# A change to a kernel

A Trainium2 kernel in raw Bass. Each change is traced through the code before it is run; then its result is given, and at the end why.

## The inputs

From the reference program:

~~~python
kernel_name = 'mk_cond_seq_d2_seqx_r4_13ce27'
~~~

The reference program's inputs, by name, type and shape:

~~~text
x: float32 [16, 256, 256]
cond_1024: float32 [16, 256]
mask_BxSxSx11_ik0: int32 [16, 256, 256, 11]
L0_cond_W_self: float32 [256, 512]
L0_cond_b_self: float32 [256]
L0_cond_w_bias: float32 [11]
L0_cond_b_bias: float32 []
L0_cond_Wq: float32 [2, 256, 256]
L0_cond_bq: float32 [2, 256]
L0_cond_Wk: float32 [2, 256, 256]
L0_cond_bk: float32 [2, 256]
L0_cond_Wout: float32 [2, 16, 16, 256]
L0_cond_bout: float32 [2, 256]
L1_cond_mat_qkv_w: float32 [768, 256]
L1_cond_q_bias: float32 [256]
L1_cond_v_bias: float32 [256]
L1_cond_scale_mul: float32 [1, 16, 1, 1]
L1_cond_proj_w: float32 [256, 256]
L1_cond_proj_b: float32 [256]
L1_cond_ada_w: float32 [1536, 256]
L1_cond_ada_b: float32 [1536]
L1_cond_fc1_w: float32 [1024, 256]
L1_cond_fc1_b: float32 [1024]
L1_cond_fc2_w: float32 [256, 1024]
L1_cond_fc2_b: float32 [256]
~~~

## The kernel

This version passes the check below. Parts that the changes do not touch are left out, as marked.

~~~python
from contextlib import ExitStack
import concourse.bass as bass
from concourse import mybir
from concourse.alu_op_type import AluOpType as ALU
F32 = mybir.dt.float32
BF16 = mybir.dt.bfloat16
F32R = mybir.dt.float32r
I32 = mybir.dt.int32
ACT = mybir.ActivationFunctionType
AX_X = mybir.AxisListType.X
P = 128
B, N, F = 16, 256, 256
T = N // P
C2 = F // P
H, HD = 16, 16
HT = P // HD
M, L = 20, 11
# ... lines 18 to 26 left out
SLOT = 16
NSLOT = 3
KROWS = NSLOT * SLOT
HH = T * 2 * H
E2 = T * 2 * M
HALF = P // 2
Q_PARTS = (0, 0, 1)
K_PARTS = (0, 1, 0)
def ge(eng, sem, value):
    if not isinstance(value, int) or value > 0:
        eng.wait_ge(sem, value)
# ... lines 38 to 51 left out
def build(nc, t):
    with ExitStack() as top:
        def alloc(scope, name, shape, dt=F32):
            return scope.enter_context(nc.sbuf_tensor(name, shape, dt))
        def sems(scope, *names):
            return [scope.enter_context(nc.semaphore(n)) for n in names]
        ps = top.enter_context(nc.psum_tensor("ps", [P, 8, 512], F32))
        x_res = alloc(top, "x_res", [P, B * T, F])
        ident = alloc(top, "ident", [P, P])
        ident_b = alloc(top, "ident_b", [P, P], BF16)
        neg_half = alloc(top, "neg_half", [P, 2 * T])
        ln_eps = alloc(top, "ln_eps", [P, 2 * T])
        zero = alloc(top, "zero", [P, 1])
        head_of_row = alloc(top, "head_of_row", [P, HT])
        w_qkv = alloc(top, "w_qkv", [P, C2, 3 * F])
        w_proj = alloc(top, "w_proj", [P, C2, F])
# ... lines 68 to 70 left out
        w1_low = alloc(top, "w1_low", [P, C2 * DFF], F32R)
        w2_low = alloc(top, "w2_low", [P, DFF * C2], F32R)
        ada = alloc(top, "ada", [P, 6 * C2, B])
        bias_qk = alloc(top, "bias_qk", [P, 2 * F])
        b_v = alloc(top, "b_v", [P, C2])
        b_proj = alloc(top, "b_proj", [P, C2])
# ... lines 77 to 83 stand in the diff
        early = top.enter_context(ExitStack())
        stats = alloc(early, "stats", [P, T, 6])
        mean_var = alloc(early, "mean_var", [P, T, 2])
        var_eps = alloc(early, "var_eps", [P, T])
        rstd = alloc(early, "rstd", [P, T])
        x_hat = alloc(early, "x_hat", [P, T, F])
        x1T = alloc(early, "x1T", [P, 2, C2, N])
        qk = alloc(early, "qk", [P, T, 2 * F])
        squares = alloc(early, "squares", [P, T, 2 * F])
        sum_sq = alloc(early, "sum_sq", [P, HH])
        minus_half = alloc(early, "minus_half", [P, HH])
        root = [alloc(early, f"root{i}", [P, HH]) for i in range(2)]
# ... lines 96 to 102 stand in the diff
        parts = part_pairs[:].rearrange("p (a w s n) -> p a w s n", a=2, w=2, s=2)
        ones_r = alloc(early, "ones_r", [P, H * N // P])
        ada_in, = sems(top, "ada_in")
        xT_in, adj_in = (sems(top, f"{n}_even", f"{n}_odd") for n in ("xT_in", "adj_in"))
        with ExitStack() as graph:
# ... lines 108 to 118 left out
            v_blocks = alloc(graph, "v_blocks", [G4, 2, H // 2, 64])
# ... lines 120 to 124 left out
            with ExitStack() as setup:
# ... lines 126 to 138 left out
                (consts_set, first_in, kv_in, small_in, exp_made, sig_made, silu_made, cond_mm,
                 cond_out, sum20_mm, nz_made, cond20_made, feat20_mm, feat20_made, kv_mm, kv_out,
                 chain, clamped, place_clamped, place_exp, v_rows_mm, v_rows_out) = sems(
# ... lines 142 to 150 left out
                def _(sp):
# ... lines 152 to 169 left out
                        sp.dma_start(dst[:], src).then_inc(late_weights, 16)
                    for v in range(V_TILES):
                        sp.wait_ge(v_rows_out, v + 1)
# ... lines 173 to 179 stand in the diff
                    nc.gpsimd.memset(head_of_row[:], 1.0).then_inc(chain, 1)
                    nc.gpsimd.memset(ones[:], 1.0).then_inc(consts_set, 1)
                    nc.gpsimd.memset(neg_half[:], -0.5).then_inc(consts_set, 1)
                    nc.gpsimd.memset(ones_sq[:], 1.0).then_inc(ones_sq_set, 1)
                    nc.gpsimd.memset(ln_eps[:], LN_EPS).then_inc(consts_set, 1)
                    nc.gpsimd.memset(zero[:], 0.0).then_inc(consts_set, 1)
                    nc.gpsimd.memset(three_halves[:], 1.5).then_inc(chain, 1)
                    pool.wait_ge(chain, 3)
                    nc.gpsimd.affine_select(out=ident[:], in_=ident[:], compare_op=ALU.not_equal, fill=1.0, base=0,
                                            pattern=[[-1, P]], channel_multiplier=1).then_inc(consts_set, 1)
                    nc.gpsimd.affine_select(out=head_of_row[:], in_=head_of_row[:], compare_op=ALU.is_ge, fill=0.0,
                                            base=0, pattern=[[-HD, HT]], channel_multiplier=1).then_inc(chain, 1)
                    pool.wait_ge(chain, 4)
                    nc.gpsimd.affine_select(out=head_of_row[:], in_=head_of_row[:], compare_op=ALU.is_ge, fill=0.0,
                                            base=HD - 1, pattern=[[HD, HT]], channel_multiplier=-1).then_inc(consts_set, 1)
# ... lines 195 to 201 stand in the diff
                        act.dma_start(dst[:], src).then_inc(small_in, 16)
                    for dst, src in ((b_k, t["b_k"]), (b_q, t["b_q"]), (b_out, t["b_out"])):
                        act.dma_start(dst[:], src).then_inc(small_in, 16)
                    act.dma_start(w_label[:], t["w_label"].partition_broadcast(P)).then_inc(small_in, 16)
# ... lines 206 to 218 stand in the diff
                    nc.scalar.activation(place_offset[:], place_offset[:], ACT.Exp).then_inc(place_exp, 1)
                    for v in range(V_TILES):
                        act.wait_ge(v_rows_mm, v + 1)
                        nc.scalar.activation(v_rows[0:v_count(v), v, :], ps[0:v_count(v), 5 + v, :], ACT.Copy).then_inc(v_rows_out, 1)
                    for c in range(2 * C2):
                        act.wait_ge(kv_mm, c + 1)
                        nc.scalar.activation(k_all[:, c, :], ps[:, K_BANKS[c], 0:B * M], ACT.Identity,
                                             bias=b_k[:, c // C2, c % C2:c % C2 + 1]).then_inc(kv_out, 1)
                @block.vector
# ... lines 228 to 234 stand in the diff
                    nc.vector.tensor_scalar(place_offset[:], place_offset[:], MAX_SCALE_MUL, None, ALU.min).then_inc(place_clamped, 1)
                    dve.wait_ge(exp_made, 1)
                    nc.vector.tensor_scalar(sig[:], exp_neg[:], 1.0, None, ALU.add).then_inc(sig_made, 1)
# ... lines 238 to 240 left out
                    nc.vector.tensor_tensor(silu[:], condT[:], sig[:], ALU.mult).then_inc(silu_made, 1)
# ... lines 242 to 247 left out
                    for k in range(C2):
                        nc.vector.tensor_tensor(cond20[:, k, :].rearrange("p (b m) -> p b m", m=M),
                                                nz20[:].rearrange("p (b m) -> p b m", m=M),
                                                q_cond[:, k, :].unsqueeze(2).broadcast_to([P, B, M]), ALU.mult).then_inc(cond20_made, 1)
                    dve.wait_ge(cond20_made, C2)
                    dve.wait_ge(feat20_mm, 1)
                    for k in range(C2):
                        nc.vector.scalar_tensor_tensor(out=feat20[:, k, :], in0=ps[:, 2 + k, 0:B * M], scalar=b_self[:, k:k + 1],
                                                       in1=cond20[:, k, :], op0=ALU.add, op1=ALU.add).then_inc(feat20_made, 1)
                    dve.wait_ge(place_exp, 1)
                    nc.vector.tensor_scalar(place_offset[:], place_offset[:], -2.0 / 3.0, None, ALU.mult).then_inc(place_exp, 1)
                @block.tensor
                def _(pe):
# ... lines 261 to 266 left out
                    pe.wait_ge(consts_set, 7)
# ... lines 268 to 289 left out
            g = dict(
# ... lines 291 to 298 left out
                row_head=row_head, parts=parts)
        attention = top.enter_context(ExitStack())
        g.update(zero=zero, w_fc1=w_fc1, w_fc2=w_fc2, w1_low=w1_low, w2_low=w2_low, b_fc1=b_fc1, b_fc2=b_fc2)
# ... lines 302 to 325 left out
    for tt in range(T):
        nc.vector.bn_stats(stats[:, tt, :], x_res[:, bass.ds(b * T + tt, 1), :].rearrange("p a f -> p (a f)")).then_inc(stats_made, 1)
def norm_moments(nc, stats, mean_var, mv_made):
    for tt in range(T):
        nc.vector.bn_aggr(mean_var[:, tt, :], stats[:, tt, :]).then_inc(mv_made, 1)
def norm_root(pool, nc, b, mean_var, g, var_eps, rstd, mv_made, eps_made, rstd_made):
    pool.wait_ge(mv_made, T * (b + 1))
    nc.gpsimd.tensor_tensor(var_eps[:], mean_var[:, :, 1], g["ln_eps"][:, 0:T], ALU.add).then_inc(eps_made, 1)
    pool.wait_ge(eps_made, b + 1)
    nc.gpsimd.tensor_tensor(rstd[:], var_eps[:], g["neg_half"][:, 0:T], ALU.pow).then_inc(rstd_made, 1)
def stages(nc, scope, early, attention, t, alloc, sems, ps, g, graph_buffers):
    x_res, ident, head_of_row = g["x_res"], g["ident"], g["head_of_row"]
# ... lines 338 to 343 left out
    ident_b, ones_r, ones_sq = g["ident_b"], g["ones_r"], g["ones_sq"]
    w_qkv, w_proj, bias_qk = g["w_qkv"], g["w_proj"], g["bias_qk"]
    b_v, b_proj, head_scale = g["b_v"], g["b_proj"], g["head_scale"]
    place_offset, row_head, parts = g["place_offset"], g["row_head"], g["parts"]
# ... lines 348 to 358 left out
        "aff_mm", "aff_out", "edge_max", "shifted", "weight_exp", "sum_made", "rec_made", "norm_made", "wT_mm", "wT_out",
        "mix_mm", "mixT_made", "out_mm", "x_made", "ada_mm", "ada_out")
# ... lines 361 to 373 stand in the diff
    o_tok = alloc(attention, "o_tok", [P, T, F])
    oT = alloc(attention, "oT", [P, C2, N])
    projT = alloc(attention, "projT", [P, C2, N])
    b_gated = alloc(attention, "b_gated", [P, C2, B])
    w1_high = alloc(attention, "w1_high", [P, C2 * DFF], F32R)
    attention.close()
    early.close()
# ... lines 381 to 416 left out
        "x2_low", "fc1_mm", "gelu_made", "h_high", "h_low", "fc2_first", "fc2_mm", "gated_dve", "gated_act", "back_mm",
        "result_made", "w1_split", "w2_split", "b2_made")
# ... lines 419 to 432 stand in the diff
        return x[:, h * N:(h + 1) * N]
    def xt_bank(n, k):
# ... lines 435 to 437 left out
    def feat_at(b):
        return x_res[:, bass.ds(b * T, T), :]
# ... lines 440 to 455 stand in the diff
            ge(sp, mix_mm, b - 1)
            rows = v_dram[bass.ds(b * M, M), :].rearrange("m (g h d) -> m g h d", g=H // 2, d=HD)
            for h in range(4):
                sp.dma_start(v_blocks[h * M:(h + 1) * M, par, :, h * HD:(h + 1) * HD], rows[:, :, h, :]).then_inc(v_in[par], 16)
# ... lines 460 to 463 left out
        def graph_turn(f, b, c, par):
            if f is not None and not (isinstance(f, int) and f == 0):
# ... lines 466 to 472 left out
            if isinstance(f, int) and f == 0:
# ... lines 474 to 476 left out
            if b is not None:
# ... lines 478 to 480 left out
                if isinstance(b, int) and b == 0:
                    sp.wait_ge(g["v_stored"], 16 * V_TILES)
# ... lines 483 to 493 stand in the diff
                sp.dma_start(parts_dram[w, :, 0], parts[:, par, w, 0].bitcast(F32)).then_inc(parts_out, 16)
        def put_low(n, par):
            for w in range(2):
                sp.wait_ge(rest_made, 2 * n + w + 1)
                sp.dma_start(parts_dram[w, :, 1], parts[:, par, w, 1].bitcast(F32)).then_inc(low_out, 16)
        def fetch(stack, par, slot, w, part):
            for c in range(C2):
                at = HALF * c + slot * SLOT
                sp.dma_start(stack[at:at + SLOT, par].bitcast(F32), parts_dram[w, :, part, :, c * N:(c + 1) * N].rearrange("h d n -> d h n")
                             ).then_inc(stack_in, 16)
        def get_high(n, par):
            sp.wait_ge(parts_out, 2 * 16 * (n + 1))
            ge(sp, st_mm, n * 8 - 8)
            for slot in range(NSLOT):
                if Q_PARTS[slot] == 0:
                    fetch(q_stack, par, slot, 0, 0)
                if K_PARTS[slot] == 0:
                    fetch(k_stack, par, slot, 1, 0)
        def get_low(n, par):
            sp.wait_ge(low_out, 2 * 16 * (n + 1))
# ... lines 514 to 525 stand in the diff
                put_low(f, par)
        sp.wait_ge(x_made, B - 2)
        sp.dma_start(x_in[:, 1], t["x"][(B - 1) * N:B * N, :].rearrange("(t p) f -> p t f", p=P)).then_inc(x_arrived[1], 16)
# ... lines 529 to 532 left out
        for c in range(C2):
            at = HALF * c + KROWS
            sp.dma_start(k_stack[at:at + 1].bitcast(F32).rearrange("o a h n -> o (a h n)").rearrange("o (p e) -> o p e", p=P),
                         ones_r[:]).then_inc(key_ones_in, 16)
        turns(turn, sp, 4, first=1, last=B + 2)
# ... lines 538 to 541 left out
        for par in range(2):
            sp.wait_ge(stored[par], 16 * (B // 2))
    @block.gpsimd
    def _(pool):
# ... lines 546 to 550 left out
        def normalise(b, par, d):
            pool.wait_ge(rec_made, 2 * b + d + 1)
            nc.gpsimd.tensor_tensor(scores[:, par, d], scores[:, par, d], inverse[:, d].unsqueeze(3).broadcast_to([P, T, H, M]),
                                    ALU.mult).then_inc(norm_made, 1)
        def graph_turn(f, b, c, par):
            if b is not None:
                shift(b, 1 - par, 0)
            if f is not None:
                ge(pool, aff_mm, 2 * (f - 1))
                for k in range(2 * C2):
                    nc.gpsimd.tensor_tensor(k_blocks[:, par, k], k_all[:, k, bass.ds(f * M, M)].unsqueeze(1).broadcast_to([P, HT, M]),
                                            own, ALU.mult).then_inc(kb_made, 1)
# ... lines 563 to 579 left out
        def roots(f):
# ... lines 581 to 585 left out
            nc.gpsimd.tensor_tensor(by[:, :, 0, :], by[:, :, 0, :], head_scale[:].unsqueeze(1).broadcast_to([P, T, H]),
                                    ALU.mult).then_inc(root_step, 1)
        def blocks_of_pairs(f, par):
            pool.wait_ge(high_made, 2 * (f + 1))
            ge(pool, s_mm, GROUPS * (f - 1))
            keys = parts[:, par, 1, 0, :].rearrange("p (k n) -> p k n", k=C2)
            thirds = keys[:, :, 0:N - 1].rearrange("p k (g e) -> p k g e", e=3)
            sums = key_sums.rearrange("p (k g) -> p k g", k=C2)
            nc.gpsimd.tensor_tensor(sums[:, :, 0:KP - 1], thirds[:, :, :, 0], thirds[:, :, :, 1], ALU.add).then_inc(pairs_made, 1)
            nc.gpsimd.tensor_tensor(sums[:, :, KP - 1], keys[:, :, N - 2], keys[:, :, N - 1], ALU.add).then_inc(pairs_made, 1)
            nc.gpsimd.tensor_copy(q_short[:, par, :], parts[:, par, 0, 0, :]).then_inc(short_made, 1)
            pool.wait_ge(pairs_made, 4 * f + 2)
            nc.gpsimd.tensor_tensor(sums[:, :, 0:KP - 1], sums[:, :, 0:KP - 1], thirds[:, :, :, 2], ALU.add).then_inc(pairs_made, 1)
# ... lines 599 to 606 stand in the diff
                norm_root(pool, nc, ahead, mean_var, g, var_eps, rstd, mv_made, eps_made, rstd_made)
            if f is not None:
                if not isinstance(f, int) or f >= ROOTS_ON_VECTOR:
                    roots(f)
                blocks_of_pairs(f, par)
            if isinstance(c, int) and c == B - 2:
# ... lines 613 to 615 left out
            if isinstance(c, int) and c == B - 1:
                pool.wait_ge(parts_out, 2 * 16 * B)
                pool.wait_ge(low_out, 2 * 16 * B)
                pool.wait_ge(s_mm, GROUPS * B)
                pool.wait_ge(x2_low, C2)
                split(w_fc2, w2_high, w2_low, w2_split)
        def ffn_root(n):
            pool.wait_ge(mv_made_f, TT * (n + 1))
            nc.gpsimd.tensor_tensor(var_eps_f[:], mean_var_f[:, :, 1], g["ln_eps"][:], ALU.add).then_inc(eps_made_f, 1)
            pool.wait_ge(eps_made_f, n + 1)
            nc.gpsimd.tensor_tensor(rstd_f[:], var_eps_f[:], g["neg_half"][:], ALU.pow).then_inc(rstd_made_f, 1)
        def split(w, high, low, made):
            whole = w[:].rearrange("p k n -> p (k n)")
            for c in range(CHUNKS):
                at = slice(c * 2 * N, (c + 1) * 2 * N)
                nc.gpsimd.tensor_copy(high[:, at], whole[:, at]).then_inc(made, 1)
                pool.wait_ge(made, 2 * c + 1)
                nc.gpsimd.tensor_tensor(low[:, at], whole[:, at], high[:, at], ALU.subtract).then_inc(made, 1)
# ... lines 634 to 641 left out
        pool.wait_ge(st_mm, 8 * B)
# ... lines 643 to 652 left out
    def _(act):
# ... lines 654 to 656 left out
        def take_queries(f, par, d):
            act.wait_ge(q_mm, 2 * f + d + 1)
            for k in range(C2):
                nc.scalar.activation(qT[:, par, d, k, :], halves(ps, 2 + d)[:, k, :], ACT.Identity,
                                     bias=b_q[:, d, k:k + 1], scale=float(HD) ** -0.5).then_inc(q_out, 1)
# ... lines 662 to 695 left out
        def shift_scale(n, par, bank=SIDE):
            act.wait_ge(xt_mm, n + 1)
            ge(act, v_mm, n - 1)
            for k in range(C2):
                nc.scalar.activation(x1T[:, par, k, :], halves(ps, bank)[:, k, :], ACT.Identity,
                                     bias=ada[:, 4 * C2 + k, bass.ds(n, 1)],
# ... lines 702 to 706 left out
        def take_v(b, par):
            act.wait_ge(v_mm, b + 1)
            ge(act, pv_mm, 4 * (b - 1))
            if isinstance(b, int):
# ... lines 711 to 721 stand in the diff
            nc.scalar.activation(probsT[:, s % 4, :], ps[:, COLS:COLS + 2, :].rearrange("p a n -> p (a n)"),
                                 ACT.Exp).then_inc(exp_made, 1)
        def take_sums(c, i):
            act.wait_ge(pv_mm, 4 * c + 2 * i + 2)
            ge(act, otok_mm, c)
            nc.scalar.activation(o_sumsT[:, i, :], ps[:, PV_BANK, :], ACT.Copy).then_inc(os_out, 1)
        def add_bias_v(d):
            act.wait_ge(ot_mm, d + 1)
            ge(act, proj_mm, d)
            for k in range(C2):
                nc.scalar.activation(oT[:, k, :], halves(ps, SIDE)[:, k, :], ACT.Identity, bias=b_v[:, k:k + 1]).then_inc(ot_out, 1)
        def gate(d):
            act.wait_ge(proj_mm, d + 1)
            ge(act, res_mm, d)
            if isinstance(d, int):
                ge(act, gated_bias, C2)
            for k in range(C2):
                nc.scalar.activation(projT[:, k, :], halves(ps, SIDE)[:, k, :], ACT.Identity, bias=b_gated[:, k, bass.ds(d, 1)],
                                     scale=ada[:, k, bass.ds(d, 1)]).then_inc(proj_out, 1)
        def high(f, par):
            ge(act, parts_out, 2 * 16 * (f - 1))
            ge(act, blocks_made, C2 * (f - 1))
# ... lines 744 to 746 left out
        def turn(f, b, c, d, par):
            for s in range(SLOTS):
                if f is not None and s in (1, 2):
                    square(f, s - 1)
                if b is not None and s == 3:
                    take_v(b, 1 - par)
# ... lines 753 to 774 stand in the diff
                take_sums(c, 1)
        def ffn_scale(n, channels=range(C2)):
            act.wait_ge(xt_mm_f, n + 1)
            ge(act, x2_low, C2 * n)
            for k in channels:
                for h in range(2):
                    b = 2 * n + h
                    nc.scalar.activation(half(x2T[:, k, :], h), half(ps[:, xt_bank(n, k), :], h), ACT.Identity,
                                         bias=ada[:, 5 * C2 + k, b:b + 1], scale=ada[:, 3 * C2 + k, b:b + 1]).then_inc(x2_out, 1)
        def ffn_gate(n):
# ... lines 785 to 788 left out
            for h in range(2):
                b = 2 * n + h
                nc.scalar.activation(half(outT[:, 1, :], h), half(ps[:, FC2_BANK + 1, :], h), ACT.Identity,
                                     bias=b2_gated[:, b:b + 1], scale=ada[:, C2 + 1, b:b + 1]).then_inc(gated_act, 1)
# ... lines 793 to 805 left out
        for s in range(STEPS):
# ... lines 807 to 809 left out
            nc.scalar.activation(hidden[:, s % RAW, :], ps[:, FC1[s % FC1_BANKS], :], ACT.Gelu, bias=b_fc1[:, m:m + 1]).then_inc(gelu_made, 1)
# ... lines 811 to 823 left out
    def _(dve):
# ... lines 825 to 836 left out
        def graph_scores(b, par, d, f=None):
# ... lines 838 to 876 left out
        def sums(b, par, d, f=None):
# ... lines 878 to 938 left out
        def take_qk(f, tt):
            dve.wait_ge(qk_mm, T * f + tt + 1)
            ge(dve, sq_made, T * f)
            nc.vector.tensor_tensor(qk[:, tt, :], ps[:, QK_BANK + tt, :], bias_qk[:], ALU.add).then_inc(qk_out, 1)
        def sum_squares(f, tt):
            dve.wait_ge(sq_made, T * f + tt + 1)
            nc.vector.tensor_reduce(sum_sq[:, tt * 2 * H:(tt + 1) * 2 * H], squares[:, tt].rearrange("p (h d) -> p h d", d=HD), AX_X,
                                    ALU.add).then_inc(ss_made, 1)
        def first_guess(f):
# ... lines 948 to 951 left out
            nc.vector.tensor_scalar(minus_half[:], sum_sq[:], -0.5, None, ALU.mult).then_inc(seeded, 1)
# ... lines 953 to 955 left out
            nc.vector.tensor_scalar(root[1][:].bitcast(I32), root[0][:].bitcast(I32), -1.0, SEED, ALU.mult, ALU.add).then_inc(seeded, 1)
        def newton(f, n):
# ... lines 958 to 960 left out
            nc.vector.tensor_tensor(root_sq[:], old[:], old[:], ALU.mult).then_inc(root_step, 1)
            dve.wait_ge(root_step, f * ROOT + 4 * n + 1)
            nc.vector.tensor_tensor(root_err[:], root_sq[:], minus_half[:], ALU.mult).then_inc(root_step, 1)
            dve.wait_ge(root_step, f * ROOT + 4 * n + 2)
            nc.vector.scalar_tensor_tensor(out=new[:], in0=root_err[:], scalar=1.5, in1=old[:], op0=ALU.add, op1=ALU.mult
                                           ).then_inc(root_step, 2)
        def roots(f):
# ... lines 968 to 972 left out
            nc.vector.tensor_tensor(by[:, :, 0, :], by[:, :, 0, :], head_scale[:].unsqueeze(1).broadcast_to([P, T, H]),
                                    ALU.mult).then_inc(root_step, 1)
        def unit_qk(f):
            dve.wait_ge(root_step, 13 * (f + 1))
            ge(dve, qkt_mm, 2 * f)
# ... lines 978 to 990 stand in the diff
                ge(dve, low_out, 2 * 16 * (f - 1))
                nc.vector.tensor_tensor(parts[:, par, w, 1, :], ps[:, QK_BANK + 1 - w, :], parts[:, par, w, 0, :], ALU.subtract).then_inc(rest_made, 1)
        def divide(d, bank=QK_BANK):
            dve.wait_ge(otok_mm, d + 1)
            places = ps[:, bank:bank + 2, :].rearrange("p t (g d) -> p t g d", d=2 * HD)
            nc.vector.reciprocal(denom[:], places[:, :, :, HD]).then_inc(den_made, 1)
            dve.wait_ge(den_made, d + 1)
            ge(dve, ot_mm, d)
            for tt in range(T):
                nc.vector.tensor_tensor(o_tok[:, tt, :].rearrange("p (c h d) -> p h c d", c=C2, d=HD),
                                        places[:, tt, :, 0:HD].rearrange("p (h c) d -> p h c d", c=C2),
                                        denom[:, tt, :].rearrange("p (h c) -> p h c", c=C2).unsqueeze(3).broadcast_to([P, HT, C2, HD]),
                                        ALU.mult).then_inc(otok_made, 1)
        def residual(d):
            dve.wait_ge(res_mm, d + 1)
            x = x_res[:, bass.ds(d * T, T), :].rearrange("p t f -> p (t f)")
            nc.vector.tensor_tensor(x, ps[:, SIDE, :], x, ALU.add).then_inc(res_made, 1)
# ... lines 1008 to 1013 stand in the diff
                    norm_stats(nc, x_res, ahead, stats, stats_made)
                    dve.wait_ge(stats_made, T * (f + 2))
# ... lines 1016 to 1024 left out
                    sum_squares(f, 1)
                    first_guess(f)
                if isinstance(f, int) and f < ROOTS_ON_VECTOR and s == 2:
# ... lines 1028 to 1035 stand in the diff
                    residual(d)
                if isinstance(c, int) and c == B - 2:
                    if s == 4:
                        statistics(0)
                        ffn_moments(0)
                    if s == 8:
                        dve.wait_ge(v_mm, B)
                        ffn_normalise(0)
                        nc.vector.tensor_scalar(b2_gated[:], ada[:, C2 + 1, :], b_fc2[:, 1:2], None, ALU.mult).then_inc(b2_made, 1)
                if isinstance(c, int) and c == B - 1 and s == 0:
                    dve.wait_ge(s_mm, GROUPS * B)
                    dve.wait_ge(parts_out, 2 * 16 * B)
# ... lines 1048 to 1056 left out
        def ffn_normalise(n):
            dve.wait_ge(rstd_made_f, n + 1)
            ge(dve, xt_mm_f, n)
            if n == 0:
                dve.wait_ge(blocks_made, C2 * B)
            for tt in range(TT):
                nc.vector.tensor_scalar(x_hat_f[:, tt, :], x_res[:, n * TT + tt, :], mean_var_f[:, tt, 0:1], rstd_f[:, tt:tt + 1],
                                        ALU.subtract, ALU.mult).then_inc(xhat_made_f, 1)
# ... lines 1065 to 1130 left out
    def _(pe):
# ... lines 1132 to 1240 left out
        def make_v(b, par):
            ge(pe, res_made, b - 2)
            for tt in range(T):
                for k in range(C2):
                    mm = nc.tensor.matmul(halves(ps, SIDE)[:, tt, :], x1T[:, par, k, tt * P:(tt + 1) * P], w_qkv[:, k, 2 * F:3 * F],
# ... lines 1246 to 1270 stand in the diff
            if d is not None:
                pe.wait_ge(otok_made, T * (d + 1))
# ... lines 1273 to 1278 left out
        def col_scores(c, par, s):
            if isinstance(c, int) and c == 0 and s == 0:
                pe.wait_ge(key_ones_in, 16 * C2)
# ... lines 1282 to 1289 stand in the diff
                    at = slice(HALF * j, HALF * j + KROWS + 1)
                    mm = nc.tensor.matmul(ps[:, COLS + j, kt * N:(kt + 1) * N], k_stack[at, par, s, kt * P:(kt + 1) * P],
                                          q_stack[at, par, s, :], start=True, stop=True)
            mm.then_inc(st_mm, 1)
        def values(c, par, hg):
            if isinstance(c, int) and c == 0 and hg == 0:
                pe.wait_ge(x_made, B)
            if hg % 2 == 0:
                ge(pe, os_out, 2 * c + hg // 2)
            pe.wait_ge(exp_made, 8 * c + 2 * hg + 2)
            for kt in range(T):
                for j in range(4):
                    place = 4 * hg + j
                    mm = nc.tensor.matmul(halves(ps, PV_BANK)[32 * j:32 * j + 32, hg % 2, :],
                                          v_ones[:, par, kt, HT * (place % 2) + place // 2, :],
                                          probsT[:, (2 * hg + j // 2) % 4, (j % 2) * 2 * N + kt * N:(j % 2) * 2 * N + (kt + 1) * N],
                                          start=(kt == 0), stop=(kt == T - 1))
            mm.then_inc(pv_mm, 1)
        def output_tokens(d, f, bank=QK_BANK):
            pe.wait_ge(os_out, 2 * (d + 1))
            if f is not None:
                pe.wait_ge(qk_out, T * (f + 1))
            else:
                pe.wait_ge(rest_made, 2 * B)
                ge(pe, otok_made, T * d)
                if bank == COLS:
                    pe.wait_ge(exp_made, 8 * B)
# ... lines 1317 to 1320 left out
            mm.then_inc(otok_mm, 1)
        def output_channels(d, f):
            pe.wait_ge(otok_made, T * (d + 1))
            pe.wait_ge(v_out, min(d + 3, B) if isinstance(d, int) else d + 3)
# ... lines 1325 to 1331 left out
            mm.then_inc(ot_mm, 1)
        def project(d):
            pe.wait_ge(ot_out, C2 * (d + 1))
# ... lines 1335 to 1338 left out
            mm.then_inc(proj_mm, 1)
        def residual(d):
            pe.wait_ge(proj_out, C2 * (d + 1))
# ... lines 1342 to 1344 left out
                                             ident[:])
            mm.then_inc(res_mm, 1)
# ... lines 1347 to 1360 stand in the diff
                    make_qk(f, par, s)
                if b is not None and s == 2:
# ... lines 1363 to 1368 left out
                    output_channels(d, f)
                if d is not None and s == 5:
# ... lines 1371 to 1376 stand in the diff
                    residual(d)
                if isinstance(c, int) and c == B - 1 and s in FIRST_AT:
                    first(FIRST_AT.index(s))
        PASSES = ((0, 0), (0, 1), (1, 0))
# ... lines 1381 to 1387 stand in the diff
            for k in range(C2):
                for tt in range(TT):
                    mm = nc.tensor.transpose(ps[:, xt_bank(n, k), tt * P:(tt + 1) * P], x_hat_f[:, tt, k * P:(k + 1) * P], ident[:])
            mm.then_inc(xt_mm_f, 1)
        def first(s):
# ... lines 1393 to 1398 left out
            if s == LEAD:
                pe.wait_ge(os_out, 2 * B)
# ... lines 1401 to 1507 left out
~~~

## The check

Each version is built for the chip and then run in the instruction-level simulator with its race detector on. The run must end, and the outputs must be finite and agree with the reference within bounds. A version can fail by a data race, a semaphore race, a deadlock, NaN or inf, wrong values, a read of memory that it has not written, or a refusal by the build. The simulator fills memory that was never written with NaN and refuses most reads of bytes that still belong to an earlier tile.

## Change 1, to the kernel above

~~~diff
--- before.py
+++ after.py
@@ -77,7 +77,7 @@
         b_fc1 = alloc(top, "b_fc1", [P, DFF // P])
         b_fc2 = alloc(top, "b_fc2", [P, C2])
         head_scale = alloc(top, "head_scale", [P, H])
-        place_offset = alloc(top, "place_offset", [HT, 2])
+        place_offset = alloc(top, "place_offset", [H, 1])
         ones_sq_set, late_weights, v_stored, v_zeroed = sems(top, "ones_sq_set", "late_weights", "v_stored", "v_zeroed")
         v_dram = nc.dram_tensor("v_dram", (B * M, 2 * F), F32, kind="Internal").ap()
         LATE = 9 * 16
@@ -96,7 +96,7 @@
         root_sq = alloc(early, "root_sq", [P, HH])
         root_err = alloc(early, "root_err", [P, HH])
         three_halves = alloc(early, "three_halves", [P, HH])
-        row_head = alloc(early, "row_head", [P, HT])
+        row_head = alloc(early, "row_head", [P, HT // 2])
         with ExitStack() as loaded:
             w_ada = alloc(loaded, "w_ada", [P, C2, 6 * F])
         part_pairs = alloc(early, "part_pairs", [P, 2 * 2 * 2 * C2 * N], F32R)
@@ -173,7 +173,7 @@
                         sp.dma_start(v_dram[v * V_BATCHES * M:v * V_BATCHES * M + v_count(v), :], v_rows[0:v_count(v), v, :]
                                      ).then_inc(v_stored, 16)
                     sp.wait_ge(kv_in, 48)
-                    sp.wait_ge(small_in, 13 * 16)
+                    sp.wait_ge(small_in, 10 * 16)
                 @block.gpsimd
                 def _(pool):
                     nc.gpsimd.memset(ident[:], 0.0).then_inc(chain, 1)
@@ -195,7 +195,9 @@
                     pool.wait_ge(consts_set, 6)
                     nc.gpsimd.tensor_copy(ident_b[:], ident[:]).then_inc(consts_set, 1)
                     nc.gpsimd.tensor_copy(ones_r[:], ones[:, 0:H * N // P]).then_inc(consts_set, 1)
-                    nc.gpsimd.tensor_scalar(row_head[:], head_of_row[:], 1.0 / 3.0, 0.0, ALU.mult, ALU.add).then_inc(consts_set, 1)
+                    nc.gpsimd.tensor_tensor(row_head[:], head_of_row[:, 0:4], head_of_row[:, 4:8], ALU.add).then_inc(chain, 1)
+                    pool.wait_ge(chain, 5)
+                    nc.gpsimd.tensor_scalar(row_head[:], row_head[:], 1.0 / 3.0, 0.0, ALU.mult, ALU.add).then_inc(consts_set, 1)
                 @block.scalar
                 def _(act):
                     for dst, src in ((b_self, t["b_self"]), (b_ada, t["b_ada"])):
@@ -206,13 +208,10 @@
                     act.dma_start(b_label[:], t["b_label"].partition_broadcast(P)).then_inc(small_in, 16)
                     act.dma_start(scale_in[:], t["scale_mul"].partition_broadcast(P)).then_inc(small_in, 16)
                     act.dma_start(bias_qk[:, 0:F], t["b_qkv_q"].partition_broadcast(P)).then_inc(small_in, 16)
-                    for e in range(2):
-                        for i in range(2):
-                            act.dma_start(place_offset[4 * e:4 * e + 4, i:i + 1], t["scale_mul"][8 * e + 4 * i:8 * e + 4 * i + 4].unsqueeze(1)
-                                          ).then_inc(small_in, 16)
+                    act.dma_start(place_offset[:], t["scale_mul"].unsqueeze(1)).then_inc(small_in, 16)
                     act.wait_ge(first_in, 80)
                     nc.scalar.activation(exp_neg[:], condT[:], ACT.Exp, scale=-1.0).then_inc(exp_made, 1)
-                    act.wait_ge(small_in, 13 * 16)
+                    act.wait_ge(small_in, 10 * 16)
                     act.wait_ge(clamped, 1)
                     nc.scalar.activation(head_scale[:], scale_in[:], ACT.Exp).then_inc(exp_made, 1)
                     act.wait_ge(place_clamped, 1)
@@ -228,7 +227,7 @@
                 def _(dve):
                     nc.vector.memset(bias_qk[:, F:2 * F], 0.0).then_inc(late_weights, 16)
                     nc.vector.memset(v_blocks[:], 0.0).then_inc(v_zeroed, 1)
-                    dve.wait_ge(small_in, 13 * 16)
+                    dve.wait_ge(small_in, 10 * 16)
                     nc.vector.tensor_scalar(scale_in[:], scale_in[:], MAX_SCALE_MUL, None, ALU.min).then_inc(clamped, 1)
                     nc.vector.tensor_scalar(b_q[:], b_q[:], float(HD) ** -0.5, None, ALU.mult).then_inc(clamped, 1)
                     nc.vector.tensor_tensor(b_out_sum[:], b_out[:, 0, :], b_out[:, 1, :], ALU.add).then_inc(clamped, 1)
@@ -361,13 +360,13 @@
     KP = (N + 2) // 3
     parts_dram = nc.dram_tensor("parts_dram", (2, HT, 2, HD, C2 * N), F32, kind="Internal").ap()
     key_sums = x_hat[:].rearrange("p t f -> p (t f)")[:, 0:C2 * KP]
-    key_blocks = alloc(attention, "key_blocks", [P, 2, C2, HT, KP], BF16)
+    key_blocks = alloc(attention, "key_blocks", [P, 2, C2, HT // 2, KP], BF16)
     q_short = alloc(attention, "q_short", [P, 2, C2 * N], BF16)
     q_stack = alloc(attention, "q_stack", [HALF + KROWS + 1, 2, HT, N], F32R)
     k_stack = alloc(attention, "k_stack", [HALF + KROWS + 1, 2, HT, N], F32R)
     v_ones = alloc(attention, "v_ones", [P, 2, T, H, 2 * HD])
     neg_max = alloc(attention, "neg_max", [P, T, H], BF16)
-    neg_maxT = alloc(attention, "neg_maxT", [HT, 2, N], F32R)
+    neg_maxT = alloc(attention, "neg_maxT", [H, N], F32R)
     probsT = alloc(attention, "probsT", [P, 4, 1024])
     o_sumsT = alloc(attention, "o_sumsT", [P, 2, 2 * N])
     denom = alloc(attention, "denom", [P, T, H])
@@ -419,14 +418,13 @@
     stored = sems(scope, "stored_even", "stored_odd")
     (stats_made, mv_made, eps_made, rstd_made, xhat_made, xt_mm, x1_out, qk_mm, qk_out, v_mm, v_out, sq_made, ss_made,
      root_step, qkn_made, qkt_mm, high_made, rest_made, short_made, parts_out, low_out, stack_in, s_mm, max_made, m_mm, m_out,
-     m_low_in, m_high_in, st_mm, exp_made, pv_mm, os_out, otok_mm, den_made, otok_made, ot_mm, ot_out, proj_mm, proj_out,
+     m_row_in, st_mm, exp_made, pv_mm, os_out, otok_mm, den_made, otok_made, ot_mm, ot_out, proj_mm, proj_out,
      res_mm, res_made, ones_set, key_ones_in, gated_bias, seeded, pairs_made, blocks_made) = sems(
         scope, "stats_made", "mv_made", "eps_made", "rstd_made", "xhat_made", "xt_mm", "x1_out", "qk_mm", "qk_out", "v_mm",
         "v_out", "sq_made", "ss_made", "root_step", "qkn_made", "qkt_mm", "high_made", "rest_made", "short_made",
-        "parts_out", "low_out", "stack_in", "s_mm", "max_made_a", "m_mm", "m_out", "m_low_in", "m_high_in", "st_mm", "exp_made_a",
+        "parts_out", "low_out", "stack_in", "s_mm", "max_made_a", "m_mm", "m_out", "m_row_in", "st_mm", "exp_made_a",
         "pv_mm_a", "os_out", "otok_mm", "den_made", "otok_made", "ot_mm", "ot_out", "proj_mm", "proj_out", "res_mm",
         "res_made", "ones_set", "key_ones_in", "gated_bias", "seeded", "pairs_made", "blocks_made")
-    m_row_in = (m_low_in, m_high_in)
     FETCHED = 2 * NSLOT * C2 * 16
     block = scope.enter_context(nc.Block())
     def half(x, h):
@@ -440,16 +438,15 @@
     SLOTS = 10
     ROOT = 13
     ROOTS_ON_VECTOR = 2
-    GROUPS = 8
-    GROUPS_AT = ((), (0,), (1,), (2,), (3,), (4,), (5,), (6,), (7,), ())
+    GROUPS = 4
+    GROUPS_AT = ((), (), (0,), (1,), (2,), (3,), (), (), (), ())
     VALUES = (3, 4, 7, 9)
     QK_BANK, PV_BANK, SIDE, COLS = 2, 0, 5, 6
     ROW_BANKS = (4, 1)
     MAX_BANK = ROW_BANKS[1]
+    MAX_AT = 6
     def groups(b, s):
         return () if b is None else GROUPS_AT[s]
-    def group_of(n):
-        return n // 4, n // 2 % 2, n % 2
     @block.sync
     def _(sp):
         def value_blocks(b, par):
@@ -483,11 +480,11 @@
                     sp.wait_ge(g["v_zeroed"], 1)
                 value_blocks(b, 1 - par)
         turns(graph_turn, sp, 3)
-        def max_row(b, par, i):
-            sp.wait_ge(m_out, 2 * b + i + 1)
+        def max_row(b, par):
+            sp.wait_ge(m_out, b + 1)
             for c in range(C2):
                 at = HALF * c + KROWS
-                sp.dma_start(q_stack[at:at + 1, par, 4 * i:4 * i + 4].bitcast(F32), neg_maxT[4 * c:4 * c + 4, i, :].bitcast(F32)).then_inc(m_row_in[i], 16)
+                sp.dma_start(q_stack[at:at + 1, par].bitcast(F32), neg_maxT[HT * c:HT * c + HT, :].bitcast(F32)).then_inc(m_row_in, 16)
         def put_high(n, par):
             for w in range(2):
                 sp.wait_ge(high_made, 2 * n + w + 1)
@@ -514,12 +511,10 @@
             fetch(q_stack, par, Q_PARTS.index(1), 0, 1)
             fetch(k_stack, par, K_PARTS.index(1), 1, 1)
         def turn(f, b, c, d, par):
-            if c is not None:
-                max_row(c, par, 1)
             if b is not None:
                 get_high(b, 1 - par)
                 get_low(b, 1 - par)
-                max_row(b, 1 - par, 0)
+                max_row(b, 1 - par)
             if f is not None:
                 ge(sp, stack_in, f * FETCHED)
                 put_high(f, par)
@@ -599,8 +594,8 @@
             nc.gpsimd.tensor_tensor(sums[:, :, KP - 1], sums[:, :, KP - 1], keys[:, :, N - 3], ALU.add).then_inc(pairs_made, 1)
             pool.wait_ge(pairs_made, 4 * f + 4)
             for k in range(C2):
-                nc.gpsimd.tensor_tensor(key_blocks[:, par, k], key_sums[:, k * KP:(k + 1) * KP].unsqueeze(1).broadcast_to([P, HT, KP]),
-                                        row_head[:].unsqueeze(2).broadcast_to([P, HT, KP]), ALU.mult).then_inc(blocks_made, 1)
+                nc.gpsimd.tensor_tensor(key_blocks[:, par, k], key_sums[:, k * KP:(k + 1) * KP].unsqueeze(1).broadcast_to([P, HT // 2, KP]),
+                                        row_head[:].unsqueeze(2).broadcast_to([P, HT // 2, KP]), ALU.mult).then_inc(blocks_made, 1)
         def turn(f, b, c, d, par):
             ahead = following(f)
             if ahead is not None:
@@ -711,11 +706,10 @@
                 act.wait_ge(ones_set, 1)
             nc.scalar.activation(v_ones[:, par, :, :, 0:HD], halves(ps, SIDE).rearrange("p t (h d) -> p t h d", d=HD),
                                  ACT.Copy).then_inc(v_out, 1)
-        def take_maxima(b, i):
-            act.wait_ge(m_mm, 2 * b + i + 1)
-            ge(act, m_row_in[i], 32 * b)
-            nc.scalar.activation(neg_maxT[:, i, :], ps[0:HT, MAX_BANK, 0:N // 2].bitcast(BF16), ACT.Identity,
-                                 bias=place_offset[:, i:i + 1]).then_inc(m_out, 1)
+        def take_maxima(b):
+            act.wait_ge(m_mm, b + 1)
+            ge(act, m_row_in, 32 * b)
+            nc.scalar.activation(neg_maxT[:], ps[0:H, MAX_BANK, 0:N // 2].bitcast(BF16), ACT.Identity, bias=place_offset[:, 0:1]).then_inc(m_out, 1)
         def probabilities(c, s):
             act.wait_ge(st_mm, 8 * c + s + 1)
             ge(act, pv_mm, 4 * c + s // 2 - 1)
@@ -753,22 +747,19 @@
                 if following(f) is not None and s == 4:
                     shift_scale(following(f), 1 - par)
                 if isinstance(c, int) and c == B - 1 and s == 0:
-                    take_maxima(c, 1)
                     act.wait_ge(s_mm, GROUPS * B)
                 if c is not None and s < 8:
                     probabilities(c, s)
                 if isinstance(c, int) and c == B - 1 and s < C2:
                     ffn_scale(0, (s,))
-                if c is not None and s == 0 and not (isinstance(c, int) and c == B - 1):
-                    take_maxima(c, 1)
                 if d is not None and s == 4:
                     add_bias_v(d)
-                if b is not None and s == 5:
-                    take_maxima(b, 0)
                 if c is not None and s == 5:
                     take_sums(c, 0)
                 if d is not None and s == 6:
                     gate(d)
+                if b is not None and s == MAX_AT:
+                    take_maxima(b)
                 if f is not None and s == 6:
                     high(f, par)
             if c is not None:
@@ -978,13 +969,14 @@
             nc.vector.tensor_tensor(qkn[:].rearrange("p t (h d) -> p (t h) d", d=HD), qk[:].rearrange("p t (h d) -> p (t h) d", d=HD),
                                     root[0][:].unsqueeze(2).broadcast_to([P, HH, HD]), ALU.mult).then_inc(qkn_made, 1)
         def maxima(b, n):
-            j, k, tt = group_of(n)
-            if n % 4 == 0:
-                ge(dve, m_mm, 2 * (b - 1) + j + 1)
+            k, tt = n // T, n % T
+            if n == 0:
+                ge(dve, m_mm, b)
             dve.wait_ge(s_mm, GROUPS * b + n + 1)
-            at = HT * j + 4 * k
-            nc.vector.tensor_reduce(neg_max[:, tt, at:at + 4], ps[:, ROW_BANKS[n % 2], 0:4 * KP].rearrange("p (a g) -> p a g", a=4), AX_X, ALU.max,
-                                    negate=True).then_inc(max_made, 1)
+            for j in range(2):
+                at = HT * k + 4 * j
+                nc.vector.tensor_reduce(neg_max[:, tt, at:at + 4], ps[:, ROW_BANKS[j], 0:4 * KP].rearrange("p (a g) -> p a g", a=4), AX_X, ALU.max,
+                                        negate=True).then_inc(max_made, 1)
         def rests(f, par):
             for w in range(2):
                 dve.wait_ge(high_made, 2 * f + w + 1)
@@ -1008,6 +1000,8 @@
         def turn(f, b, c, d, par):
             ahead = following(f)
             for s in range(SLOTS):
+                if f is not None and s == 5:
+                    unit_qk(f)
                 for n in groups(b, s):
                     maxima(b, n)
                 if ahead is not None and s == 0:
@@ -1028,8 +1022,6 @@
                     roots(f)
                 if d is not None and s == 3:
                     divide(d)
-                if f is not None and s == 5:
-                    unit_qk(f)
                 if f is not None and s == 6:
                     rests(f, par)
                 if d is not None and s == 8:
@@ -1246,25 +1238,24 @@
                                           start=(k == 0), stop=(k == C2 - 1))
             mm.then_inc(v_mm, 1)
         def row_scores(b, par, n):
-            j, k, tt = group_of(n)
+            k, tt = n // T, n % T
             if n == 0:
                 pe.wait_ge(short_made, b + 1)
-            if n in (0, 2):
-                pe.wait_ge(blocks_made, C2 * b + k + 1)
-            ge(pe, max_made, GROUPS * b + n - 1)
-            if n == 1:
-                ge(pe, m_out, 2 * b)
+                ge(pe, m_out, b)
                 if isinstance(b, int) and b == 0:
                     pe.wait_ge(mixT_made, C2 * B)
-            if n == 5:
-                pe.wait_ge(m_out, 2 * b + 1)
-            nc.tensor.matmul(ps[:, ROW_BANKS[n % 2], 0:4 * KP], q_short[:, par, k * N + tt * P:k * N + (tt + 1) * P],
-                             key_blocks[:, par, k, 4 * j:4 * j + 4, :].rearrange("p a g -> p (a g)"), start=True, stop=True).then_inc(s_mm, 1)
-        def max_transposed(b, i):
-            pe.wait_ge(max_made, GROUPS * b + 4 * (i + 1))
+            if tt == 0:
+                pe.wait_ge(blocks_made, C2 * b + k + 1)
+            ge(pe, max_made, 2 * (GROUPS * b + n))
+            for j in range(2):
+                rows = slice(j * HALF, (j + 1) * HALF)
+                mm = nc.tensor.matmul(ps[:, ROW_BANKS[j], 0:4 * KP], q_short[rows, par, k * N + tt * P:k * N + (tt + 1) * P],
+                                      key_blocks[rows, par, k].rearrange("p a g -> p (a g)"), start=True, stop=True)
+            mm.then_inc(s_mm, 1)
+        def max_transposed(b):
+            pe.wait_ge(max_made, 2 * GROUPS * (b + 1))
             for tt in range(T):
-                mm = nc.tensor.transpose(ps[0:HT, MAX_BANK, tt * P // 2:(tt + 1) * P // 2].bitcast(BF16),
-                                         neg_max[:, tt, HT * i:HT * (i + 1)], ident_b[:])
+                mm = nc.tensor.transpose(ps[0:H, MAX_BANK, tt * P // 2:(tt + 1) * P // 2].bitcast(BF16), neg_max[:, tt, :], ident_b[:])
             mm.then_inc(m_mm, 1)
         def split_qk(f, d):
             pe.wait_ge(qkn_made, f + 1)
@@ -1282,8 +1273,7 @@
                 pe.wait_ge(wT_out, 2 * B)
             if s == 0:
                 pe.wait_ge(stack_in, FETCHED * (c + 1))
-            if s % 4 == 0:
-                pe.wait_ge(m_row_in[s // 4], 32 * (c + 1))
+                pe.wait_ge(m_row_in, 32 * (c + 1))
             ge(pe, exp_made, 8 * c + s)
             for kt in range(T):
                 for j in range(C2):
@@ -1347,14 +1337,9 @@
         def turn(f, b, c, d, par):
             for s in range(SLOTS):
                 if isinstance(c, int) and c == B - 1 and s == 0:
-                    max_transposed(c, 1)
                     ffn_norm(0)
                 if c is not None and s < 8:
                     col_scores(c, par, s)
-                if c is not None and s == 0 and not (isinstance(c, int) and c == B - 1):
-                    max_transposed(c, 1)
-                if b is not None and s == 5:
-                    max_transposed(b, 0)
                 for n in groups(b, s):
                     row_scores(b, 1 - par, n)
                 if f is not None and s < 2:
@@ -1371,6 +1356,8 @@
                     project(d)
                 if f is not None and s == 6:
                     split_qk(f, d)
+                if b is not None and s == MAX_AT:
+                    max_transposed(b)
                 if c is not None and s in VALUES:
                     values(c, par, VALUES.index(s))
                 if d is not None and s == 7:
@@ -1381,7 +1368,7 @@
         def ffn_norm(n):
             pe.wait_ge(xhat_made_f, TT * (n + 1))
             if n == 0:
-                pe.wait_ge(m_out, 2 * B)
+                pe.wait_ge(m_out, B)
             if n == 1:
                 pe.wait_ge(otok_made, T * B)
             ge(pe, x2_out, 2 * C2 * n)
~~~

### Trace

1. The diff, in order.
- `place_offset` goes from [8,2] to [16,1]; `row_head` from [P,8] to [P,4].
- SP, ACT and DVE now wait for `small_in` 160 instead of 208.
- Pool folds `head_of_row` into `row_head` with a new `chain` increment, then scales it in place.
- ACT loads `place_offset` with one DMA instead of four.
- `key_blocks` goes to [P,2,2,4,86] bf16, and `neg_maxT` to [16,256].
- One `m_row_in` replaces two semaphores. GROUPS is 4, at slots 2 to 5, and MAX_AT is 6.
- `max_row`, `take_maxima`, `max_transposed` run once per batch.
- `maxima` reduces banks 4 and 1 per group. `unit_qk` moves ahead of `maxima` in slot 5.
- `row_scores` issues two K=64 matmuls per group. `col_scores` waits once, on the single `m_row_in`, and `ffn_norm` takes a new count.

2. `small_in` count. The ACT DMAs are b_self, b_ada (2), b_k, b_q, b_out (5), w_label (6), b_label (7), scale_in (8), bias_qk (9), place_offset (10). That is 160, matching all three printed waits. The one DMA has a [16,1] source and destination and writes every element read later by min, Exp and the -2/3 multiply, all on `[:]`.

3. Pool constants. `chain` reaches 3 from the memsets and 4 from the first select of `head_of_row`. The second select raises `consts_set`, whose six increments precede `wait_ge(consts_set, 6)`. The fold therefore reads finished data, raises `chain` to 5, and `wait_ge(chain, 5)` orders the in-place scale. `consts_set` still ends at 9. Both instructions have SBUF operands, legal for Pool.

4. Is the folded mask right? Partition p belongs to head p//16, and the fold puts 1 in column (p//16)%4. Rows 0 to 63 hold heads 0 to 3 and rows 64 to 127 hold heads 4 to 7. Matmul j contracts only rows 64j to 64j+63, so column a is head 4j+a. The terms dropped were zeros. Width 4*86=344 fp32 fits a bank.

5. Are two row tiles a collision? The Trainium skill's PSUM page warns that different row tiles must not write one bank at the same time. Here j=0 writes bank 4 and j=1 writes bank 1. Start partitions 0 and 64 match the operands. One `s_mm` on the second is enough, since the TensorE page says matmuls complete in program order.

6. Head order. `at = HT*k + 4*j` stores head 8k+4j+a in natural order. The transpose of `neg_max[:, tt, :]` yields 16 partitions in that order, both operands bf16. `scale_mul` is natural too. `neg_maxT[8c:8c+8]` goes into `q_stack[at, par]`, eight heads by 256, in the old head positions. Four groups with two reduces each write all 2*16 columns.

7. Reuse of banks 4 and 1. For b=0, n=0 waits for `mixT_made`; n=1 waits max_made 2, n=2 waits 4, n=3 waits 6. For b=5, n=0 waits `m_out` 5 and `max_made` 40. `max_transposed(5)` waits 48, then writes bank 1; ACT reads it after m_mm 6; batch 6 waits m_out 6 before either matmul. DVE waits `m_mm` b before overwriting `neg_max`. For b=15 the transpose waits 128, and `ffn_norm(0)` waits m_out 16, which implies all reduces ended. No bank is touched by two engines unordered.

8. Operand buffers. Pool rewrites `key_blocks[:, par]` for f after `s_mm` 4*(f-1), covering f-2. `q_short` is under the same wait. `GROUPS * B` is 64, equal to 16*4 increments.

9. `m_row_in`. Each batch adds two DMAs, 32. Could batch b+1's increments fill batch b's wait? ACT's `take_maxima(b+1)` first waits 32*(b+1), and SP issues those DMAs only after m_out b+2. Only full values are awaited. The `q_stack` row is rewritten after `get_high(b)` has waited st_mm 8*(b-1) on the same SP queue, so batch b-2 has been read.

10. Does the new order hang? In a middle turn f=5, b=4, c=3: PE slot 2 issues n=0, DVE reduces it in slot 2, and so on to n=3 in slot 5. DVE now does `unit_qk(5)` before `maxima(4,3)`. It needs root_step 78; the seeds are before slot 5 (the vector roots at slot 2 follow `first_guess`), and Pool's `roots` needs nothing from slot 5. PE slot 6 runs `split_qk` then `max_transposed(4)`, waiting max_made 40, already issued by DVE before `rests` in slot 6. ACT slot 6 runs `gate`, `take_maxima(4)`, `high(5)`; the first needs PE slot 5, the second the PE transpose, the third the split. SP then passes m_out 5, and only afterwards `put_high(5)`. `col_scores(4)` waits 160 in the next turn. No cycle shows.

11. Ends. Turn 1 has b=0: `ge(act, m_row_in, 0)` vanishes and every count starts at zero. Turn 16 has f None, b=15: slots 2 to 6 still run. Turn 17 starts with `ffn_norm(0)`, whose 16 has been reached without any work of turn 17.

12. Layout. `key_blocks` shrinks from 5504 to 2752 bytes per partition, `neg_maxT` from 2048 to 1024, so later attention buffers slide down. Buffers allocated after `attention.close()` and `early.close()` reuse that space. Could `x2T` or `w2_high` now reach `q_stack` while `col_scores(B-1)` reads it? Pool waits parts_out, low_out, s_mm and x2_low for `w2_high`; ACT waits s_mm before `ffn_scale`. None of those covers `q_stack` reads. The FFN allocation lines are left out, so overlap cannot be shown. The same holds for attention buffers over graph buffers.

13. Left-out waits on `small_in`, `m_out` or `max_made` cannot be checked; every printed user has been rescaled. Total space only falls.

14. Weighing. No printed line yields a fault. The riskiest new access is the paired write to banks 4 and 1, closed by `ge(pe, max_made, 2 * (GROUPS * b + n))` and `ge(pe, m_out, b)`. The remaining danger is a race through shifted overlays. The forecast is that the version passes.

Verdict before the run: it passes the check (chance of passing: 71 in 100).

### Result

The version passed the check.

## Why change 1 passed

A near version failed with a data race:

~~~text
RaceCondition: Serialization hazard (Pool instruction with Q7 core 4 reading SBUF partitions 64-79 then Pool instruction with Q7 core 0 reading SBUF partitions 64-79): the earlier instruction is Pool instruction #18 and engine Pool is only synchronized with Pool instructions through #16 when the current instruction issues; two Q7 cores both reading, or both writing, the same 16 SBUF partitions at the same time can corrupt data and hang the Pool engine (seen on trn2 hardware). Make the Pool engine wait for the earlier instruction's completion before it issues the current one.
Earlier instruction:
[cut]
~~~

From that version to this one:

~~~diff
--- before.py
+++ after.py
@@ -196,8 +196,7 @@
                     nc.gpsimd.tensor_copy(ident_b[:], ident[:]).then_inc(consts_set, 1)
                     nc.gpsimd.tensor_copy(ones_r[:], ones[:, 0:H * N // P]).then_inc(consts_set, 1)
-                    for j in range(2):
-                        rows = slice(j * HALF, (j + 1) * HALF)
-                        nc.gpsimd.tensor_scalar(row_head[rows], head_of_row[rows, 4 * j:4 * j + 4], 1.0 / 3.0, 0.0, ALU.mult, ALU.add
-                                                ).then_inc(consts_set, 1)
+                    nc.gpsimd.tensor_tensor(row_head[:], head_of_row[:, 0:4], head_of_row[:, 4:8], ALU.add).then_inc(chain, 1)
+                    pool.wait_ge(chain, 5)
+                    nc.gpsimd.tensor_scalar(row_head[:], row_head[:], 1.0 / 3.0, 0.0, ALU.mult, ALU.add).then_inc(consts_set, 1)
                 @block.scalar
                 def _(act):
~~~

The easiest place to break was the Pool construction of `row_head`, whose two halves come from different column ranges. The passing version folds with one full-height instruction, `nc.gpsimd.tensor_tensor(row_head[:], head_of_row[:, 0:4], head_of_row[:, 4:8], ALU.add)`. Every operand starts at partition 0, so each Q7 core keeps the same 16 partitions as in the full-height copies before it. `pool.wait_ge(chain, 5)` then orders the in-place scale after the fold.

The near version scaled `row_head[rows]` in two halves. With j=1 the operand starts at partition 64. Cores are counted from that start, so core 0 reads partitions 64-79. In a full-height instruction core 4 reads them, exactly the message's pair. The half j=0 stops at partition 63, so #18 is likely one of the full-height copies to `ident_b` or `ones_r`; the message does not name it. No wait separates those copies from the halves, and Pool was synchronized only through #16.

The deciding rule comes from the message: two Q7 cores must not both read, or both write, the same 16 partitions unordered. The skill supports only that consecutive Pool instructions are no barrier between cores. The fold needs no extra mask, because each row's head lies in just one of the two column ranges.

On a chip. No chip run of this version is shown, and a pass in the simulator leaves that open.

The trace in hindsight. The forecast was right. Step 3 came closest: it followed the fold and `wait_ge(chain, 5)`, but tested only data readiness and "legal for Pool". It never compared start partitions with the unwaited copies before the fold, so the risk shown by the near run was not closed. Step 14 named banks 4 and 1 as riskiest; their waits do hold.

Recounted: `small_in` 10*16=160, `consts_set` 9, `max_made` 40, 48 and 128, `s_mm` 64, `m_row_in` 160, `root_step` 78, and `key_blocks` 5504 to 2752 bytes.

Steps 12 and 13 rested on left-out lines. The pass settles, for this checker, the doubts about shifted overlays and unseen waits.

To carry over. When a Pool instruction is cut to a partition slice, compare its start partition with earlier unwaited Pool instructions: where both read, or both write, the same 16 partitions, a different start puts another Q7 core on them, so keep one start, or put a wait for completion or an explicit drain between them.
